# Conditioning path at start-up: q moved to VectorE, full-precision product for the score weights, first-chunk work redistributed across engines

A Trainium2 kernel in raw Bass, reviewed for correctness before it was run.

## The reference

~~~python
import numpy as np
import jax
import jax.numpy as jnp
def _softmax(x, axis=-1):
    return jax.nn.softmax(x, axis=axis)
def _gelu(x):
    return jax.nn.gelu(x, approximate=True)
def _silu(x):
    return jax.nn.silu(x)
def _sigmoid(x):
    return jax.nn.sigmoid(x)
def _layernorm(x, axis=-1, eps=1e-05):
    m = jnp.mean(x, axis=axis, keepdims=True)
    v = jnp.var(x, axis=axis, keepdims=True)
    return (x - m) / jnp.sqrt(v + eps)
def _scatter_add(tgt, idx, src, axis=0):
    return tgt.at[idx].add(src)
def _segment_sum(src, seg, n):
    return jax.ops.segment_sum(src, seg, n)
kernel_name = 'mk_cond_resid_d1_seqx_r2_7f8ea8'
def setup_inputs(seed: int=0):
    np.random.seed(seed)
    _w = jnp.asarray
    def _rec_inputs():
        import jax
        import jax.numpy as jnp
        _rk = jax.random.key(seed)
        x = -5.722e-05 + 0.9998 * jax.random.normal(jax.random.fold_in(_rk, 1), (2, 2048, 512), jnp.float32)
        _lenS = 2048 - jax.random.randint(jax.random.fold_in(_rk, 7), (2,), 0, max(1, 2048 // 4) + 1, jnp.int32)
        _lenS2 = 2048 - jax.random.randint(jax.random.fold_in(_rk, 8), (2,), 0, max(1, 2048 // 4) + 1, jnp.int32)
        cond_1024 = -0.0142567 + 1.00875 * jax.random.normal(jax.random.fold_in(_rk, 11), (2, 512), jnp.float32)
        return (x, cond_1024)
    x, cond_1024 = _rec_inputs()
    def _L0_cond_setup():
        import jax, jax.numpy as jnp
        import numpy as np
        MODEL_DIM = 512
        NUM_HEADS = 16
        HEAD_DIM = MODEL_DIM // NUM_HEADS
        BATCH = 16
        KEY_LEN = 2048
        key = jax.random.key(seed)
        ks = jax.random.split(key, 10)
        u = lambda k, shape: jax.random.uniform(k, shape, jnp.float32, -0.5, 0.5)
        return {'hidden_states': jax.random.normal(ks[0], (BATCH, 1, MODEL_DIM), jnp.float32), 'key_value_states': jax.random.normal(ks[1], (BATCH, KEY_LEN, MODEL_DIM), jnp.float32), 'Wq': u(ks[2], (MODEL_DIM, MODEL_DIM)), 'bq': u(ks[3], (MODEL_DIM,)), 'Wk': u(ks[4], (MODEL_DIM, MODEL_DIM)), 'bk': u(ks[5], (MODEL_DIM,)), 'Wv': u(ks[6], (MODEL_DIM, MODEL_DIM)), 'bv': u(ks[7], (MODEL_DIM,)), 'Wo': u(ks[8], (MODEL_DIM, MODEL_DIM)), 'bo': u(ks[9], (MODEL_DIM,))}
    _L0_cond_all = _L0_cond_setup()
    _L0_cond_in = {k: v for k, v in _L0_cond_all.items() if k in ('Wq', 'bq', 'Wk', 'bk', 'Wv', 'bv', 'Wo', 'bo')}
    del _L0_cond_all
    return {'x': x, 'cond_1024': cond_1024, 'L0_cond_Wq': _L0_cond_in['Wq'], 'L0_cond_bq': _L0_cond_in['bq'], 'L0_cond_Wk': _L0_cond_in['Wk'], 'L0_cond_bk': _L0_cond_in['bk'], 'L0_cond_Wv': _L0_cond_in['Wv'], 'L0_cond_bv': _L0_cond_in['bv'], 'L0_cond_Wo': _L0_cond_in['Wo'], 'L0_cond_bo': _L0_cond_in['bo']}
def reference(x, cond_1024, L0_cond_Wq, L0_cond_bq, L0_cond_Wk, L0_cond_bk, L0_cond_Wv, L0_cond_bv, L0_cond_Wo, L0_cond_bo):
    import jax
    import jax.numpy as jnp
    def _L0_cond_ref(hidden_states, key_value_states, Wq, bq, Wk, bk, Wv, bv, Wo, bo):
        import jax, jax.numpy as jnp
        import numpy as np
        MODEL_DIM = 512
        NUM_HEADS = 16
        HEAD_DIM = MODEL_DIM // NUM_HEADS
        BATCH = 16
        KEY_LEN = 2048
        B, K = (key_value_states.shape[0], key_value_states.shape[1])
        H, Dh = (NUM_HEADS, HEAD_DIM)
        q = hidden_states @ Wq.T + bq
        k = key_value_states @ Wk.T + bk
        v = key_value_states @ Wv.T + bv
        q = q.reshape(B, 1, H, Dh).transpose(0, 2, 1, 3)
        k = k.reshape(B, K, H, Dh).transpose(0, 2, 1, 3)
        v = v.reshape(B, K, H, Dh).transpose(0, 2, 1, 3)
        q = q / jnp.sqrt(jnp.asarray(Dh, q.dtype))
        scores = jnp.einsum('bhqd,bhkd->bhqk', q, k)[:, :, 0, :]
        attn = jnp.clip(scores, 0.0, 1.0)
        context = attn[..., None] * v
        context = context.transpose(0, 2, 1, 3).reshape(B, K, H * Dh)
        output = context @ Wo.T + bo
        return output
    x = x + _L0_cond_ref(cond_1024[:, None, :], x, L0_cond_Wq, L0_cond_bq, L0_cond_Wk, L0_cond_bk, L0_cond_Wv, L0_cond_bv, L0_cond_Wo, L0_cond_bo)
    return x
_drawn_inputs = setup_inputs
def setup_inputs(seed=0):
    import zlib
    import numpy as np
    out = dict(_drawn_inputs(seed))
    spreads = {}
    factors = {'L0_cond_bo': 5.945}
    for name, (base, spread) in spreads.items():
        noise = np.random.default_rng([zlib.crc32(name.encode()), seed]).standard_normal(out[name].shape)
        drawn = base * np.exp(spread * noise) if base else spread * noise
        out[name] = jnp.asarray(drawn.astype(out[name].dtype))
    for name, factor in factors.items():
        out[name] = (out[name] * factor).astype(out[name].dtype)
    return out
~~~

## The kernel before

This version passed the check below.

~~~python
from contextlib import ExitStack
import numpy as np
import concourse.bass as bass
from concourse import mybir
P = 128
BATCH = 2
LEN = 2048
D = 512
HEADS = 16
HEAD_DIM = D // HEADS
KT = D // P
MT = D // P
NT = D // P
ROWS = 512
PER_BATCH = LEN // ROWS
CHUNKS = BATCH * PER_BATCH
REP = P // HEADS
CHUNK = KT * ROWS
WARM_UP = 9
SCALE = float(HEAD_DIM) ** -0.5
ROW_HI, ROW_LO, ROW_SMALL = 0, HEADS, 2 * HEADS
C_SELECT = 0
C_SAME = C_SELECT + P
C_HEAD = C_SAME + P
C_LO = C_HEAD + HEADS
C_ALL = C_LO + 1
F32 = mybir.dt.float32
F32R = mybir.dt.float32r
ALU = mybir.AluOpType
ACT = mybir.ActivationFunctionType
def build(nc, x_t, wv_t, wo_t, wq_t, wk_t, cond_t, columns, constants, out_t):
    with ExitStack() as ctx:
        def sb(name, shape, dtype=F32):
            return ctx.enter_context(nc.sbuf_tensor(name, shape, dtype))
        def sem(name):
            return ctx.enter_context(nc.semaphore(name))
        x_all = sb("x_all", [P, CHUNKS * CHUNK])
        def staged(chunk):
            return x_all[:, chunk * CHUNK:(chunk + 1) * CHUNK].rearrange("p (t n) -> p t n", t=KT)
        wv_raw, wo_raw, wk_raw, wq_raw = (staged(c) for c in (4, 5, 6, 7))
        x_hi = sb("x_hi", [P, BATCH, KT, ROWS], F32R)
        x_lo = sb("x_lo", [P, BATCH, KT, ROWS], F32R)
        wv_hi = sb("wv_hi", [P, KT, D], F32R)
        wv_lo = sb("wv_lo", [P, KT, D], F32R)
        wo_hi = sb("wo_hi", [P, MT, D], F32R)
        wo_lo = sb("wo_lo", [P, MT, D], F32R)
        a_for_hi = sb("a_for_hi", [P, BATCH, KT, P], F32R)
        a_for_lo = sb("a_for_lo", [P, BATCH, KT, P], F32R)
        select = sb("select", [P, P], F32R)
        score_hi = sb("score_hi", [P, ROWS], F32R)
        score_parts = sb("score_parts", [P, ROWS], F32R)
        relu = sb("relu", [P, ROWS])
        attn = sb("attn", [P, ROWS])
        context = sb("context", [P, MT, ROWS])
        ctx_hi = sb("ctx_hi", [P, BATCH, MT, ROWS], F32R)
        ctx_lo = sb("ctx_lo", [P, BATCH, MT, ROWS], F32R)
        wq_hi, wq_lo = ctx_hi[:, 0, :, :], ctx_lo[:, 0, :, :]
        wk_hi, wk_lo = ctx_hi[:, 1, :, :], ctx_lo[:, 1, :, :]
        cond = sb("cond", [P, KT, BATCH])
        cond_parts = sb("cond_parts", [P, KT, 2, BATCH], F32R)
        warm = context[:, 0, :].bitcast(mybir.dt.bfloat16)
        cols = sb("cols", [P, 4, MT])
        const = sb("const", [P, C_ALL])
        q_sum = sb("q_sum", [P, MT, BATCH])
        q_heads = sb("q_heads", [P, MT, BATCH * HEADS])
        q_heads_parts = sb("q_heads_parts", [P, MT, 2, BATCH * HEADS], F32R)
        a_sum = sb("a_sum", [P, KT, BATCH, HEADS])
        bk_q = sb("bk_q", [P, MT, BATCH])
        c_score = sb("c_score", [P, BATCH])
        bq, bk, bv, bo = (cols[:, n, :] for n in range(4))
        def bank(name):
            return ctx.enter_context(nc.psum_tensor(name, [P, 512], F32))
        v_bank = [bank(f"v_bank{m}") for m in range(MT)]
        o_bank = [bank(f"o_bank{n}") for n in range(2)]
        s_bank = bank("s_bank")
        b_bank = bank("b_bank")
        q_psum = o_bank[0][:, 0:MT * 2 * BATCH].rearrange("p (m s b) -> p m s b", m=MT, s=2)
        c_psum = o_bank[0][:, 64:64 + MT * BATCH].rearrange("p (m b) -> p m b", m=MT)
        a_psum = o_bank[1][:, 0:KT * 2 * BATCH * HEADS].rearrange("p (k s n) -> p k s n", k=KT, s=2)
        wv_loaded = [sem(f"wv_loaded{k}") for k in range(KT)]
        x0_loaded = [sem(f"x0_loaded{k}") for k in range(KT)]
        small_loaded = sem("small_loaded")
        wq_loaded = [sem(f"wq_loaded{k}") for k in range(KT)]
        wk_loaded = [sem(f"wk_loaded{m}") for m in range(MT)]
        wo_loaded = sem("wo_loaded")
        x_loaded = sem("x_loaded")
        stored = sem("stored")
        wv_hi_ready, wv_lo_ready = sem("wv_hi_ready"), sem("wv_lo_ready")
        wo_hi_ready, wo_lo_ready = sem("wo_hi_ready"), sem("wo_lo_ready")
        warm_ready = sem("warm_ready")
        wq_hi_ready, wq_lo_ready = sem("wq_hi_ready"), sem("wq_lo_ready")
        wk_hi_ready, wk_lo_ready = sem("wk_hi_ready"), sem("wk_lo_ready")
        cond_hi_ready, cond_ready = sem("cond_hi_ready"), sem("cond_ready")
        q_done, q_half_ready, q_sum_ready, q_scaled = sem("q_done"), sem("q_half_ready"), sem("q_sum_ready"), sem("q_scaled")
        q_hi_ready, q_ready = sem("q_hi_ready"), sem("q_ready")
        a_half_ready, a_sum_ready = sem("a_half_ready"), sem("a_sum_ready")
        a_done, c_done = sem("a_done"), sem("c_done")
        zeros_ready, a_hi_ready, a_ready = sem("zeros_ready"), sem("a_hi_ready"), sem("a_ready")
        c_ready, select_ready = sem("c_ready"), sem("select_ready")
        x0_hi_ready = sem("x0_hi_ready")
        x_hi_ready = sem("x_hi_ready")
        x_lo_ready = sem("x_lo_ready")
        score_done, score_hi_ready, score_parts_ready = sem("score_done"), sem("score_hi_ready"), sem("score_parts_ready")
        spread_done, relu_ready, attn_ready = sem("spread_done"), sem("relu_ready"), sem("attn_ready")
        v_done, context_ready = sem("v_done"), sem("context_ready")
        ctx_hi_ready, ctx_lo_ready = sem("ctx_hi_ready"), sem("ctx_lo_ready")
        o_done, out_ready = sem("o_done"), sem("out_ready")
        def wait(eng, semaphore, count):
            if not isinstance(count, int) or count > 0:
                eng.wait_ge(semaphore, count)
        def x_chunk(c, first=0, tiles=KT):
            return x_all[:, bass.ds(c * CHUNK + first * ROWS, tiles * ROWS)]
        block = ctx.enter_context(nc.Block())
        @block.sync
        def _(sp):
            def x0_and_wv(k):
                sp.dma_start(x_chunk(0, k, 1), x_t[0, :, k * ROWS:(k + 1) * ROWS]).then_inc(x0_loaded[k], 16)
                sp.dma_start(wv_raw[:, k, :], wv_t[:, k, :]).then_inc(wv_loaded[k], 16)
            x0_and_wv(0)
            x0_and_wv(1)
            for to, of in ((cond[:, :, :], cond_t), (cols[:, :, :], columns), (const[:, :], constants)):
                sp.dma_start(to, of).then_inc(small_loaded, 16)
            for k in range(KT):
                sp.dma_start(wq_raw[:, k, :], wq_t[:, k, :]).then_inc(wq_loaded[k], 16)
            for m in range(MT):
                sp.dma_start(wk_raw[:, m, :], wk_t[:, m, :]).then_inc(wk_loaded[m], 16)
            x0_and_wv(2)
            x0_and_wv(3)
            sp.dma_start(x_chunk(1), x_t[1]).then_inc(x_loaded, 16)
            sp.dma_start(wo_raw, wo_t).then_inc(wo_loaded, 16)
            sp.wait_ge(wv_lo_ready, KT)
            sp.wait_ge(wo_lo_ready, MT)
            sp.wait_ge(wk_lo_ready, MT)
            sp.wait_ge(wq_lo_ready, KT)
            with sp.Fori(2, CHUNKS) as c:
                sp.wait_ge(x_loaded, 16 * c - 16)
                sp.dma_start(x_chunk(c), x_t[bass.ds(c, 1)].rearrange("a p n -> (a p) n")).then_inc(x_loaded, 16)
            with sp.Fori(0, CHUNKS - 1) as c:
                sp.wait_ge(out_ready, NT * c + NT)
                sp.dma_start(out_t[bass.ds(c, 1)].rearrange("a p n -> (a p) n"), x_chunk(c)).then_inc(stored, 16)
            for n in range(NT):
                sp.wait_ge(out_ready, NT * (CHUNKS - 1) + n + 1)
                sp.dma_start(out_t[CHUNKS - 1, :, n * ROWS:(n + 1) * ROWS], x_chunk(CHUNKS - 1, n, 1)).then_inc(stored, 16)
            sp.wait_ge(stored, 16 * (CHUNKS - 1 + NT))
        @block.tensor
        def _(pe):
            def product(out, w_hi, w_lo, y_hi, y_lo, first, last):
                pe.matmul(out, w_hi, y_hi, start=first, stop=False)
                pe.matmul(out, w_hi, y_lo, start=False, stop=False)
                return pe.matmul(out, w_lo, y_hi, start=False, stop=last)
            def value_tile(b, m, k):
                at = slice(m * P, (m + 1) * P)
                return product(v_bank[m][:, :], wv_hi[:, k, at], wv_lo[:, k, at],
                               x_hi[:, b, k, :], x_lo[:, b, k, :], k == 0, k == KT - 1)
            def scores(c, b):
                wait(pe, x_lo_ready, KT * c + KT)
                wait(pe, score_parts_ready, c)
                for k in range(KT):
                    pe.matmul(s_bank[:, :], a_for_hi[:, b, k, :], x_hi[:, b, k, :], start=k == 0, stop=False)
                    mm = pe.matmul(s_bank[:, :], a_for_lo[:, b, k, :], x_lo[:, b, k, :], start=False, stop=k == KT - 1)
                mm.then_inc(score_done, 1)
            def values(c, b, m):
                wait(pe, context_ready, MT * (c - 1) + m + 1)
                for k in range(KT):
                    mm = value_tile(b, m, k)
                mm.then_inc(v_done, 1)
            def spread(c):
                wait(pe, score_parts_ready, c + 1)
                wait(pe, relu_ready, c)
                pe.matmul(b_bank[:, :], select[:, :], score_parts[:, :], start=True, stop=True).then_inc(spread_done, 1)
            def outputs(c, b):
                if isinstance(c, int) and c == 0:
                    pe.wait_ge(wo_lo_ready, MT)
                wait(pe, ctx_lo_ready, MT * c + MT)
                for n in range(NT):
                    wait(pe, out_ready, NT * c + n - 1)
                    at = slice(n * P, (n + 1) * P)
                    for m in range(MT):
                        mm = product(o_bank[n % 2][:, :], wo_hi[:, m, at], wo_lo[:, m, at],
                                     ctx_hi[:, b, m, :], ctx_lo[:, b, m, :], m == 0, m == MT - 1)
                    mm.then_inc(o_done, 1)
            def step(c, b):
                scores(c, b)
                values(c, b, 0)
                spread(c)
                for m in range(1, MT):
                    values(c, b, m)
                outputs(c - 1, 1 - b)
            def first_values(k):
                pe.wait_ge(x0_hi_ready, k + 1)
                pe.wait_ge(wv_hi_ready, k + 1)
                at = [slice(m * P, (m + 1) * P) for m in range(MT)]
                for m in range(MT):
                    pe.matmul(v_bank[m][:, :], wv_hi[:, k, at[m]], x_hi[:, 0, k, :], start=k == 0, stop=False)
                pe.wait_ge(x_lo_ready, k + 1)
                for m in range(MT):
                    pe.matmul(v_bank[m][:, :], wv_hi[:, k, at[m]], x_lo[:, 0, k, :], start=False, stop=False)
                pe.wait_ge(wv_lo_ready, k + 1)
                for m in range(MT):
                    mm = pe.matmul(v_bank[m][:, :], wv_lo[:, k, at[m]], x_hi[:, 0, k, :], start=False, stop=k == KT - 1)
                    if k == KT - 1:
                        mm.then_inc(v_done, 1)
            def small_product(out, w_hi, w_lo, y_parts, first, last):
                pe.matmul(out, w_hi, y_parts, start=first, stop=False)
                return pe.matmul(out[:, 0, :], w_lo, y_parts[:, 0, :], start=False, stop=last)
            pe.wait_ge(warm_ready, 1)
            for _ in range(WARM_UP):
                pe.matmul(b_bank[:, :], warm[:, 0:P], warm[:, 0:ROWS], start=True, stop=True)
            first_values(0)
            first_values(1)
            pe.wait_ge(cond_ready, 1)
            pe.wait_ge(wq_hi_ready, KT)
            pe.wait_ge(wq_lo_ready, KT)
            for m in range(MT):
                at = slice(m * P, (m + 1) * P)
                for k in range(KT):
                    mm = small_product(q_psum[:, m, :, :], wq_hi[:, k, at], wq_lo[:, k, at], cond_parts[:, k, :, :],
                                       k == 0, k == KT - 1)
            mm.then_inc(q_done, 1)
            pe.wait_ge(q_ready, 1)
            pe.wait_ge(wk_hi_ready, MT)
            pe.wait_ge(wk_lo_ready, MT)
            for k in range(KT):
                at = slice(k * P, (k + 1) * P)
                for m in range(MT):
                    mm = small_product(a_psum[:, k, :, :], wk_hi[:, m, at], wk_lo[:, m, at], q_heads_parts[:, m, :, :],
                                       m == 0, m == MT - 1)
            mm.then_inc(a_done, 1)
            pe.matmul(c_psum, const[:, C_SAME:C_SAME + P], bk_q[:, :, :], start=True, stop=True).then_inc(c_done, 1)
            first_values(2)
            pe.wait_ge(x_lo_ready, KT)
            pe.wait_ge(a_ready, 3 * BATCH)
            scores(0, 0)
            first_values(3)
            pe.wait_ge(select_ready, 1)
            spread(0)
            pe.wait_ge(c_ready, 1)
            step(1, 1)
            with pe.Fori(0, PER_BATCH - 1) as i:
                for b in range(BATCH):
                    step(2 * i + 2 + b, b)
            outputs(CHUNKS - 1, 1)
        @block.scalar
        def _(act):
            def first_hi(k):
                act.wait_ge(x0_loaded[k], 16)
                nc.scalar.copy(x_hi[:, 0, k, :], x_chunk(0, k, 1)).then_inc(x0_hi_ready, 1)
                act.wait_ge(wv_loaded[k], 16)
                nc.scalar.copy(wv_hi[:, k, :], wv_raw[:, k, :]).then_inc(wv_hi_ready, 1)
            first_hi(0)
            first_hi(1)
            for k in range(KT):
                act.wait_ge(wq_loaded[k], 16)
                nc.scalar.copy(wq_hi[:, k, :], wq_raw[:, k, :]).then_inc(wq_hi_ready, 1)
            for m in range(MT):
                act.wait_ge(wk_loaded[m], 16)
                nc.scalar.copy(wk_hi[:, m, :], wk_raw[:, m, :]).then_inc(wk_hi_ready, 1)
            first_hi(2)
            first_hi(3)
            def hi_of_x(c, b):
                act.wait_ge(x_loaded, 16 * c)
                wait(act, v_done, MT * (c - 1))
                nc.scalar.copy(x_hi[:, b, :, :].rearrange("p k n -> p (k n)"), x_chunk(c)).then_inc(x_hi_ready, 1)
            def round_scores(c):
                wait(act, score_done, c + 1)
                wait(act, score_parts_ready, c)
                nc.scalar.copy(score_hi[:, :], s_bank[:, :]).then_inc(score_hi_ready, 1)
            def relu_scores(c, b):
                wait(act, spread_done, c + 1)
                wait(act, attn_ready, c)
                nc.scalar.activation(relu[:, :], b_bank[:, :], ACT.Relu, bias=c_score[:, b:b + 1]).then_inc(relu_ready, 1)
            def hi_of_context(c, b, m):
                wait(act, context_ready, MT * c + m + 1)
                if m == 0:
                    wait(act, o_done, NT * (c - 1))
                nc.scalar.copy(ctx_hi[:, b, m, :], context[:, m, :]).then_inc(ctx_hi_ready, 1)
            hi_of_x(1, 1)
            round_scores(0)
            act.wait_ge(c_ready, 1)
            relu_scores(0, 0)
            hi_of_context(0, 0, 0)
            round_scores(1)
            for m in range(1, MT):
                hi_of_context(0, 0, m)
            act.wait_ge(wo_loaded, 16)
            for m in range(MT):
                nc.scalar.copy(wo_hi[:, m, :], wo_raw[:, m, :]).then_inc(wo_hi_ready, 1)
            relu_scores(1, 1)
            for m in range(MT):
                hi_of_context(1, 1, m)
            with act.Fori(0, PER_BATCH - 1) as i:
                for b in range(BATCH):
                    c = 2 * i + 2 + b
                    hi_of_x(c, b)
                    round_scores(c)
                    relu_scores(c, b)
                    for m in range(MT):
                        hi_of_context(c, b, m)
        @block.gpsimd
        def _(pool):
            nc.gpsimd.memset(a_for_hi[:, :, :, :].bitcast(F32), 0.0).then_inc(zeros_ready, 1)
            nc.gpsimd.memset(a_for_lo[:, :, :, :].bitcast(F32), 0.0).then_inc(zeros_ready, 1)
            pool.wait_ge(small_loaded, 48)
            nc.gpsimd.tensor_copy(select[:, :], const[:, C_SELECT:C_SELECT + P]).then_inc(select_ready, 1)
        @block.vector
        def _(dve):
            def lo_part(to, of, hi):
                return nc.vector.tensor_tensor(to, of, hi.bitcast(F32), ALU.subtract)
            def first_lo(k):
                dve.wait_ge(x0_hi_ready, k + 1)
                lo_part(x_lo[:, 0, k, :], x_chunk(0, k, 1), x_hi[:, 0, k, :]).then_inc(x_lo_ready, 1)
                dve.wait_ge(wv_hi_ready, k + 1)
                lo_part(wv_lo[:, k, :], wv_raw[:, k, :], wv_hi[:, k, :]).then_inc(wv_lo_ready, 1)
            nc.vector.memset(context[:, 0, :], 0.0).then_inc(warm_ready, 1)
            first_lo(0)
            first_lo(1)
            dve.wait_ge(small_loaded, 48)
            nc.vector.tensor_copy(cond_parts[:, :, 0, :], cond[:, :, :]).then_inc(cond_hi_ready, 1)
            dve.wait_ge(cond_hi_ready, 1)
            lo_part(cond_parts[:, :, 1, :], cond[:, :, :], cond_parts[:, :, 0, :]).then_inc(cond_ready, 1)
            for k in range(KT):
                dve.wait_ge(wq_hi_ready, k + 1)
                lo_part(wq_lo[:, k, :], wq_raw[:, k, :], wq_hi[:, k, :]).then_inc(wq_lo_ready, 1)
            dve.wait_ge(q_done, 1)
            nc.vector.tensor_tensor(q_sum[:, :, :], q_psum[:, :, 0, :], bq.unsqueeze(2).to_broadcast([P, MT, BATCH]),
                                    ALU.add).then_inc(q_half_ready, 1)
            dve.wait_ge(q_half_ready, 1)
            nc.vector.tensor_tensor(q_sum[:, :, :], q_sum[:, :, :], q_psum[:, :, 1, :], ALU.add).then_inc(q_sum_ready, 1)
            dve.wait_ge(q_sum_ready, 1)
            nc.vector.scalar_tensor_tensor(
                out=q_heads[:, :, :].rearrange("p m (b h) -> p (m b) h", b=BATCH),
                in0=q_sum[:, :, :].rearrange("p m b -> p (m b)").unsqueeze(2).to_broadcast([P, MT * BATCH, HEADS]),
                scalar=SCALE, in1=const[:, C_HEAD:C_HEAD + HEADS].unsqueeze(1).to_broadcast([P, MT * BATCH, HEADS]),
                op0=ALU.mult, op1=ALU.mult).then_inc(q_scaled, 1)
            nc.vector.scalar_tensor_tensor(
                out=bk_q[:, :, :], in0=q_sum[:, :, :], scalar=SCALE,
                in1=bk.unsqueeze(2).to_broadcast([P, MT, BATCH]), op0=ALU.mult, op1=ALU.mult)
            dve.wait_ge(q_scaled, 1)
            nc.vector.tensor_copy(q_heads_parts[:, :, 0, :], q_heads[:, :, :]).then_inc(q_hi_ready, 1)
            dve.wait_ge(q_hi_ready, 1)
            lo_part(q_heads_parts[:, :, 1, :], q_heads[:, :, :], q_heads_parts[:, :, 0, :]).then_inc(q_ready, 1)
            for m in range(MT):
                dve.wait_ge(wk_hi_ready, m + 1)
                lo_part(wk_lo[:, m, :], wk_raw[:, m, :], wk_hi[:, m, :]).then_inc(wk_lo_ready, 1)
            first_lo(2)
            dve.wait_ge(a_done, 1)
            a_flat = a_sum[:, :, :, :].rearrange("p k b h -> p k (b h)")
            nc.vector.tensor_copy(a_flat, a_psum[:, :, 0, :]).then_inc(a_half_ready, 1)
            dve.wait_ge(a_half_ready, 1)
            nc.vector.tensor_tensor(a_flat, a_flat, a_psum[:, :, 1, :], ALU.add).then_inc(a_sum_ready, 1)
            dve.wait_ge(a_sum_ready, 1)
            dve.wait_ge(zeros_ready, 2)
            for b in range(BATCH):
                twice = a_sum[:, :, b, :].unsqueeze(2).to_broadcast([P, KT, 2, HEADS])
                for to in (a_for_hi, a_for_lo):
                    nc.vector.tensor_copy(to[:, b, :, ROW_HI:ROW_LO + HEADS].rearrange("p k (s h) -> p k s h", s=2),
                                          twice).then_inc(a_ready, 1)
                dve.wait_ge(a_ready, 3 * b + 1)
                lo_part(a_for_hi[:, b, :, ROW_SMALL:ROW_SMALL + HEADS], a_sum[:, :, b, :],
                        a_for_hi[:, b, :, ROW_HI:ROW_HI + HEADS]).then_inc(a_ready, 1)
            first_lo(3)
            dve.wait_ge(c_done, 1)
            nc.vector.tensor_reduce(c_score[:, :], c_psum.rearrange("p m b -> p b m"), mybir.AxisListType.X,
                                    ALU.add).then_inc(c_ready, 1)
            def split_scores(c):
                wait(dve, score_hi_ready, c + 1)
                wait(dve, spread_done, c)
                nc.vector.scalar_tensor_tensor(
                    out=score_parts[:, :], in0=score_hi[:, :].bitcast(F32), scalar=const[:, C_LO:C_LO + 1],
                    in1=s_bank[:, :], op0=ALU.mult, op1=ALU.add).then_inc(score_parts_ready, 1)
            def lo_of_context(c, b, m):
                wait(dve, ctx_hi_ready, MT * c + m + 1)
                lo_part(ctx_lo[:, b, m, :], context[:, m, :], ctx_hi[:, b, m, :]).then_inc(ctx_lo_ready, 1)
            def clip_scores(c):
                wait(dve, relu_ready, c + 1)
                nc.vector.tensor_scalar(attn[:, :], relu[:, :], 1.0, None, ALU.min).then_inc(attn_ready, 1)
                wait(dve, attn_ready, c + 1)
            def context_tile(c, b, m):
                wait(dve, v_done, MT * c + m + 1)
                nc.vector.scalar_tensor_tensor(
                    out=context[:, m, :], in0=v_bank[m][:, :], scalar=bv[:, m:m + 1], in1=attn[:, :],
                    op0=ALU.add, op1=ALU.mult).then_inc(context_ready, 1)
                if m >= 1:
                    lo_of_context(c, b, m - 1)
                if m == MT - 1:
                    lo_of_context(c, b, m)
            def step(c, b):
                split_scores(c)
                clip_scores(c)
                for m in range(MT):
                    context_tile(c, b, m)
            def add_output(c, n):
                wait(dve, o_done, NT * c + n + 1)
                x_tile = x_chunk(c, n, 1)
                nc.vector.scalar_tensor_tensor(
                    out=x_tile, in0=o_bank[n % 2][:, :], scalar=bo[:, n:n + 1], in1=x_tile,
                    op0=ALU.add, op1=ALU.add).then_inc(out_ready, 1)
            def lo_of_x(c, b, first, tiles):
                wait(dve, x_hi_ready, c)
                lo_part(x_lo[:, b, first:first + tiles, :], x_chunk(c, first, tiles),
                        x_hi[:, b, first:first + tiles, :]).then_inc(x_lo_ready, tiles)
            split_scores(0)
            lo_of_x(1, 1, 0, KT)
            clip_scores(0)
            context_tile(0, 0, 0)
            context_tile(0, 0, 1)
            split_scores(1)
            context_tile(0, 0, 2)
            context_tile(0, 0, 3)
            for m in range(MT):
                dve.wait_ge(wo_hi_ready, m + 1)
                lo_part(wo_lo[:, m, :], wo_raw[:, m, :], wo_hi[:, m, :]).then_inc(wo_lo_ready, 1)
            clip_scores(1)
            for m in range(MT):
                context_tile(1, 1, m)
            with dve.Fori(0, PER_BATCH - 1) as i:
                for b in range(BATCH):
                    c = 2 * i + 2 + b
                    add_output(c - 2, 0)
                    lo_of_x(c, b, 0, KT // 2)
                    add_output(c - 2, 1)
                    lo_of_x(c, b, KT // 2, KT // 2)
                    for n in range(2, NT):
                        add_output(c - 2, n)
                    step(c, b)
            for c in (CHUNKS - 2, CHUNKS - 1):
                for n in range(NT):
                    add_output(c, n)
def constant_columns():
    const = np.zeros((P, C_ALL), np.float32)
    p = np.arange(P)
    head = p // REP
    for first in (ROW_HI, ROW_LO, ROW_SMALL):
        const[first:first + HEADS, C_SELECT:C_SELECT + P] = np.arange(HEADS)[:, None] == head[None, :]
    const[:, C_SAME:C_SAME + P] = head[:, None] == head[None, :]
    const[:, C_HEAD:C_HEAD + HEADS] = head[:, None] == np.arange(HEADS)[None, :]
    const[ROW_LO:ROW_LO + HEADS, C_LO] = -1.0
    return const
def by_value_tile(w):
    w = w.reshape(HEADS, MT, REP, *w.shape[1:])
    return np.moveaxis(w, 1, 2).reshape(P, MT, *w.shape[3:])
def kernel(x, cond_1024, L0_cond_Wq, L0_cond_bq, L0_cond_Wk, L0_cond_bk, L0_cond_Wv, L0_cond_bv, L0_cond_Wo,
           L0_cond_bo):
    import concourse.bacc as bacc
    from concourse.bass_utils import run_bass_kernel_spmd
    x, cond, Wq, bq, Wk, bk, Wv, bv, Wo, bo = (
        np.asarray(a) for a in (x, cond_1024, L0_cond_Wq, L0_cond_bq, L0_cond_Wk, L0_cond_bk, L0_cond_Wv,
                                L0_cond_bv, L0_cond_Wo, L0_cond_bo))
    def in_by_out(w):
        w = by_value_tile(w).reshape(P, MT, KT, P)
        return w.transpose(3, 2, 1, 0).reshape(P, KT, D)
    laid = {
        "x_t": x.reshape(BATCH, PER_BATCH, ROWS, KT, P).transpose(1, 0, 4, 3, 2).reshape(CHUNKS, P, CHUNK),
        "wv_t": in_by_out(Wv),
        "wo_t": by_value_tile(Wo.T),
        "wq_t": in_by_out(Wq),
        "wk_t": by_value_tile(Wk),
        "cond_t": cond.reshape(BATCH, KT, P).transpose(2, 1, 0),
        "columns": np.stack([by_value_tile(bq), by_value_tile(bk), by_value_tile(bv), bo.reshape(NT, P).T], axis=1),
        "constants": constant_columns(),
    }
    laid = {name: np.ascontiguousarray(a) for name, a in laid.items()}
    nc = bacc.Bacc("TRN2", target_bir_lowering=False, num_devices=1)
    ins = [nc.dram_tensor(name, a.shape, mybir.dt.from_np(a.dtype), kind="ExternalInput").ap()
           for name, a in laid.items()]
    out = nc.dram_tensor("out_t", (CHUNKS, P, CHUNK), F32, kind="ExternalOutput").ap()
    build(nc, *ins, out)
    r = run_bass_kernel_spmd(nc, [laid], core_ids=[0])
    out = r.results[0]["out_t"].reshape(PER_BATCH, BATCH, P, NT, ROWS)
    return out.transpose(1, 0, 4, 3, 2).reshape(BATCH, LEN, D)
~~~

## The change

The change shortens the start-up before the steady loop. The query is computed on VectorE as row products of `wq_raw` with a broadcast `cond`. The score weights then come from plain fp32 matmuls of `wk_raw` with `q_heads`, so neither weight needs a hi/lo split. Those small matmuls are threaded between the value matmuls of `first_values(2, ...)` to keep TensorE busy. Half of the first chunk's low parts move to GpSimd.

~~~diff
--- before.py
+++ after.py
@@ -15,8 +15,9 @@
 PER_BATCH = LEN // ROWS
 CHUNKS = BATCH * PER_BATCH
 REP = P // HEADS
 CHUNK = KT * ROWS
+A_AHEAD = 4
 WARM_UP = 9
 SCALE = float(HEAD_DIM) ** -0.5
 ROW_HI, ROW_LO, ROW_SMALL = 0, HEADS, 2 * HEADS
 C_SELECT = 0
@@ -27,9 +28,9 @@
 F32 = mybir.dt.float32
 F32R = mybir.dt.float32r
 ALU = mybir.AluOpType
 ACT = mybir.ActivationFunctionType
-def build(nc, x_t, wv_t, wo_t, wq_t, wk_t, cond_t, columns, constants, out_t):
+def build(nc, x_t, wv_t, wo_t, wq_t, wk_t, cond_rows, columns, constants, out_t):
     with ExitStack() as ctx:
         def sb(name, shape, dtype=F32):
             return ctx.enter_context(nc.sbuf_tensor(name, shape, dtype))
         def sem(name):
@@ -53,19 +54,16 @@
         attn = sb("attn", [P, ROWS])
         context = sb("context", [P, MT, ROWS])
         ctx_hi = sb("ctx_hi", [P, BATCH, MT, ROWS], F32R)
         ctx_lo = sb("ctx_lo", [P, BATCH, MT, ROWS], F32R)
-        wq_hi, wq_lo = ctx_hi[:, 0, :, :], ctx_lo[:, 0, :, :]
-        wk_hi, wk_lo = ctx_hi[:, 1, :, :], ctx_lo[:, 1, :, :]
-        cond = sb("cond", [P, KT, BATCH])
-        cond_parts = sb("cond_parts", [P, KT, 2, BATCH], F32R)
+        cond = sb("cond", [P, BATCH, D])
+        q_product = sb("q_product", [P, D])
         warm = context[:, 0, :].bitcast(mybir.dt.bfloat16)
         cols = sb("cols", [P, 4, MT])
         const = sb("const", [P, C_ALL])
+        q_raw = sb("q_raw", [P, MT, BATCH])
         q_sum = sb("q_sum", [P, MT, BATCH])
         q_heads = sb("q_heads", [P, MT, BATCH * HEADS])
-        q_heads_parts = sb("q_heads_parts", [P, MT, 2, BATCH * HEADS], F32R)
-        a_sum = sb("a_sum", [P, KT, BATCH, HEADS])
         bk_q = sb("bk_q", [P, MT, BATCH])
         c_score = sb("c_score", [P, BATCH])
         bq, bk, bv, bo = (cols[:, n, :] for n in range(4))
         def bank(name):
@@ -73,32 +71,29 @@
         v_bank = [bank(f"v_bank{m}") for m in range(MT)]
         o_bank = [bank(f"o_bank{n}") for n in range(2)]
         s_bank = bank("s_bank")
         b_bank = bank("b_bank")
-        q_psum = o_bank[0][:, 0:MT * 2 * BATCH].rearrange("p (m s b) -> p m s b", m=MT, s=2)
-        c_psum = o_bank[0][:, 64:64 + MT * BATCH].rearrange("p (m b) -> p m b", m=MT)
-        a_psum = o_bank[1][:, 0:KT * 2 * BATCH * HEADS].rearrange("p (k s n) -> p k s n", k=KT, s=2)
+        a_psum = o_bank[1][:, 0:KT * BATCH * HEADS].rearrange("p (k n) -> p k n", k=KT)
+        c_psum = o_bank[0][:, 0:MT * BATCH].rearrange("p (m b) -> p m b", m=MT)
         wv_loaded = [sem(f"wv_loaded{k}") for k in range(KT)]
         x0_loaded = [sem(f"x0_loaded{k}") for k in range(KT)]
+        cond_loaded = sem("cond_loaded")
         small_loaded = sem("small_loaded")
-        wq_loaded = [sem(f"wq_loaded{k}") for k in range(KT)]
-        wk_loaded = [sem(f"wk_loaded{m}") for m in range(MT)]
+        wq_loaded = [sem(f"wq_loaded{m}") for m in range(MT)]
+        wk_loaded = sem("wk_loaded")
         wo_loaded = sem("wo_loaded")
         x_loaded = sem("x_loaded")
         stored = sem("stored")
         wv_hi_ready, wv_lo_ready = sem("wv_hi_ready"), sem("wv_lo_ready")
         wo_hi_ready, wo_lo_ready = sem("wo_hi_ready"), sem("wo_lo_ready")
         warm_ready = sem("warm_ready")
-        wq_hi_ready, wq_lo_ready = sem("wq_hi_ready"), sem("wq_lo_ready")
-        wk_hi_ready, wk_lo_ready = sem("wk_hi_ready"), sem("wk_lo_ready")
-        cond_hi_ready, cond_ready = sem("cond_hi_ready"), sem("cond_ready")
-        q_done, q_half_ready, q_sum_ready, q_scaled = sem("q_done"), sem("q_half_ready"), sem("q_sum_ready"), sem("q_scaled")
-        q_hi_ready, q_ready = sem("q_hi_ready"), sem("q_ready")
-        a_half_ready, a_sum_ready = sem("a_half_ready"), sem("a_sum_ready")
+        q_raw_ready, q_sum_ready, q_ready = sem("q_raw_ready"), sem("q_sum_ready"), sem("q_ready")
         a_done, c_done = sem("a_done"), sem("c_done")
         zeros_ready, a_hi_ready, a_ready = sem("zeros_ready"), sem("a_hi_ready"), sem("a_ready")
         c_ready, select_ready = sem("c_ready"), sem("select_ready")
         x0_hi_ready = sem("x0_hi_ready")
+        x0_lo_ready = sem("x0_lo_ready")
+        x0_lo_rest_ready = sem("x0_lo_rest_ready")
         x_hi_ready = sem("x_hi_ready")
         x_lo_ready = sem("x_lo_ready")
         score_done, score_hi_ready, score_parts_ready = sem("score_done"), sem("score_hi_ready"), sem("score_parts_ready")
         spread_done, relu_ready, attn_ready = sem("spread_done"), sem("relu_ready"), sem("attn_ready")
@@ -117,22 +112,21 @@
                 sp.dma_start(x_chunk(0, k, 1), x_t[0, :, k * ROWS:(k + 1) * ROWS]).then_inc(x0_loaded[k], 16)
                 sp.dma_start(wv_raw[:, k, :], wv_t[:, k, :]).then_inc(wv_loaded[k], 16)
             x0_and_wv(0)
             x0_and_wv(1)
-            for to, of in ((cond[:, :, :], cond_t), (cols[:, :, :], columns), (const[:, :], constants)):
+            sp.dma_start(cond[:, :, :], cond_rows.unsqueeze(0).to_broadcast([P, BATCH, D])).then_inc(cond_loaded, 16)
+            for m in range(MT):
+                sp.dma_start(wq_raw[:, m, :], wq_t[:, m, :]).then_inc(wq_loaded[m], 16)
+            for to, of in ((cols[:, :, :], columns), (const[:, :], constants)):
                 sp.dma_start(to, of).then_inc(small_loaded, 16)
-            for k in range(KT):
-                sp.dma_start(wq_raw[:, k, :], wq_t[:, k, :]).then_inc(wq_loaded[k], 16)
-            for m in range(MT):
-                sp.dma_start(wk_raw[:, m, :], wk_t[:, m, :]).then_inc(wk_loaded[m], 16)
+            sp.dma_start(wk_raw, wk_t).then_inc(wk_loaded, 16)
             x0_and_wv(2)
             x0_and_wv(3)
             sp.dma_start(x_chunk(1), x_t[1]).then_inc(x_loaded, 16)
             sp.dma_start(wo_raw, wo_t).then_inc(wo_loaded, 16)
             sp.wait_ge(wv_lo_ready, KT)
             sp.wait_ge(wo_lo_ready, MT)
-            sp.wait_ge(wk_lo_ready, MT)
-            sp.wait_ge(wq_lo_ready, KT)
+            sp.wait_ge(a_done, 1)
             with sp.Fori(2, CHUNKS) as c:
                 sp.wait_ge(x_loaded, 16 * c - 16)
                 sp.dma_start(x_chunk(c), x_t[bass.ds(c, 1)].rearrange("a p n -> (a p) n")).then_inc(x_loaded, 16)
             with sp.Fori(0, CHUNKS - 1) as c:
@@ -152,9 +146,9 @@
                 at = slice(m * P, (m + 1) * P)
                 return product(v_bank[m][:, :], wv_hi[:, k, at], wv_lo[:, k, at],
                                x_hi[:, b, k, :], x_lo[:, b, k, :], k == 0, k == KT - 1)
             def scores(c, b):
-                wait(pe, x_lo_ready, KT * c + KT)
+                wait(pe, x_lo_ready, KT * c)
                 wait(pe, score_parts_ready, c)
                 for k in range(KT):
                     pe.matmul(s_bank[:, :], a_for_hi[:, b, k, :], x_hi[:, b, k, :], start=k == 0, stop=False)
                     mm = pe.matmul(s_bank[:, :], a_for_lo[:, b, k, :], x_lo[:, b, k, :], start=False, stop=k == KT - 1)
@@ -185,54 +179,51 @@
                 spread(c)
                 for m in range(1, MT):
                     values(c, b, m)
                 outputs(c - 1, 1 - b)
-            def first_values(k):
+            def first_values(k, between=()):
+                between = iter(between)
+                at = [slice(m * P, (m + 1) * P) for m in range(MT)]
                 pe.wait_ge(x0_hi_ready, k + 1)
                 pe.wait_ge(wv_hi_ready, k + 1)
-                at = [slice(m * P, (m + 1) * P) for m in range(MT)]
                 for m in range(MT):
                     pe.matmul(v_bank[m][:, :], wv_hi[:, k, at[m]], x_hi[:, 0, k, :], start=k == 0, stop=False)
-                pe.wait_ge(x_lo_ready, k + 1)
+                    a_product(next(between, None))
+                if k < KT // 2:
+                    pe.wait_ge(x0_lo_ready, k + 1)
+                else:
+                    pe.wait_ge(x0_lo_rest_ready, k - KT // 2 + 1)
                 for m in range(MT):
                     pe.matmul(v_bank[m][:, :], wv_hi[:, k, at[m]], x_lo[:, 0, k, :], start=False, stop=False)
+                    a_product(next(between, None))
                 pe.wait_ge(wv_lo_ready, k + 1)
                 for m in range(MT):
                     mm = pe.matmul(v_bank[m][:, :], wv_lo[:, k, at[m]], x_hi[:, 0, k, :], start=False, stop=k == KT - 1)
                     if k == KT - 1:
                         mm.then_inc(v_done, 1)
-            def small_product(out, w_hi, w_lo, y_parts, first, last):
-                pe.matmul(out, w_hi, y_parts, start=first, stop=False)
-                return pe.matmul(out[:, 0, :], w_lo, y_parts[:, 0, :], start=False, stop=last)
+                    a_product(next(between, None))
+            def a_product(tiles):
+                if tiles is not None:
+                    k, m = tiles
+                    mm = pe.matmul(a_psum[:, k, :], wk_raw[:, m, k * P:(k + 1) * P], q_heads[:, m, :],
+                                   start=m == 0, stop=m == MT - 1)
+                    if (k, m) == a_tiles[-1]:
+                        mm.then_inc(a_done, 1)
+            a_tiles = [(k, m) for k in range(KT) for m in range(MT)]
             pe.wait_ge(warm_ready, 1)
             for _ in range(WARM_UP):
                 pe.matmul(b_bank[:, :], warm[:, 0:P], warm[:, 0:ROWS], start=True, stop=True)
             first_values(0)
             first_values(1)
-            pe.wait_ge(cond_ready, 1)
-            pe.wait_ge(wq_hi_ready, KT)
-            pe.wait_ge(wq_lo_ready, KT)
-            for m in range(MT):
-                at = slice(m * P, (m + 1) * P)
-                for k in range(KT):
-                    mm = small_product(q_psum[:, m, :, :], wq_hi[:, k, at], wq_lo[:, k, at], cond_parts[:, k, :, :],
-                                       k == 0, k == KT - 1)
-            mm.then_inc(q_done, 1)
-            pe.wait_ge(q_ready, 1)
-            pe.wait_ge(wk_hi_ready, MT)
-            pe.wait_ge(wk_lo_ready, MT)
-            for k in range(KT):
-                at = slice(k * P, (k + 1) * P)
-                for m in range(MT):
-                    mm = small_product(a_psum[:, k, :, :], wk_hi[:, m, at], wk_lo[:, m, at], q_heads_parts[:, m, :, :],
-                                       m == 0, m == MT - 1)
-            mm.then_inc(a_done, 1)
+            pe.wait_ge(wk_loaded, 16)
+            pe.wait_ge(q_ready, 2)
+            for tiles in a_tiles[:A_AHEAD]:
+                a_product(tiles)
+            first_values(2, a_tiles[A_AHEAD:])
             pe.matmul(c_psum, const[:, C_SAME:C_SAME + P], bk_q[:, :, :], start=True, stop=True).then_inc(c_done, 1)
-            first_values(2)
-            pe.wait_ge(x_lo_ready, KT)
+            first_values(3)
             pe.wait_ge(a_ready, 3 * BATCH)
             scores(0, 0)
-            first_values(3)
             pe.wait_ge(select_ready, 1)
             spread(0)
             pe.wait_ge(c_ready, 1)
             step(1, 1)
@@ -248,14 +239,8 @@
                 act.wait_ge(wv_loaded[k], 16)
                 nc.scalar.copy(wv_hi[:, k, :], wv_raw[:, k, :]).then_inc(wv_hi_ready, 1)
             first_hi(0)
             first_hi(1)
-            for k in range(KT):
-                act.wait_ge(wq_loaded[k], 16)
-                nc.scalar.copy(wq_hi[:, k, :], wq_raw[:, k, :]).then_inc(wq_hi_ready, 1)
-            for m in range(MT):
-                act.wait_ge(wk_loaded[m], 16)
-                nc.scalar.copy(wk_hi[:, m, :], wk_raw[:, m, :]).then_inc(wk_hi_ready, 1)
             first_hi(2)
             first_hi(3)
             def hi_of_x(c, b):
                 act.wait_ge(x_loaded, 16 * c)
@@ -299,67 +284,60 @@
         @block.gpsimd
         def _(pool):
             nc.gpsimd.memset(a_for_hi[:, :, :, :].bitcast(F32), 0.0).then_inc(zeros_ready, 1)
             nc.gpsimd.memset(a_for_lo[:, :, :, :].bitcast(F32), 0.0).then_inc(zeros_ready, 1)
-            pool.wait_ge(small_loaded, 48)
+            pool.wait_ge(small_loaded, 32)
             nc.gpsimd.tensor_copy(select[:, :], const[:, C_SELECT:C_SELECT + P]).then_inc(select_ready, 1)
+            for k in range(KT // 2, KT):
+                pool.wait_ge(x0_hi_ready, k + 1)
+                nc.gpsimd.tensor_tensor(x_lo[:, 0, k, :], x_chunk(0, k, 1), x_hi[:, 0, k, :].bitcast(F32),
+                                        ALU.subtract).then_inc(x0_lo_rest_ready, 1)
         @block.vector
         def _(dve):
             def lo_part(to, of, hi):
                 return nc.vector.tensor_tensor(to, of, hi.bitcast(F32), ALU.subtract)
             def first_lo(k):
-                dve.wait_ge(x0_hi_ready, k + 1)
-                lo_part(x_lo[:, 0, k, :], x_chunk(0, k, 1), x_hi[:, 0, k, :]).then_inc(x_lo_ready, 1)
+                if k < KT // 2:
+                    dve.wait_ge(x0_hi_ready, k + 1)
+                    lo_part(x_lo[:, 0, k, :], x_chunk(0, k, 1), x_hi[:, 0, k, :]).then_inc(x0_lo_ready, 1)
                 dve.wait_ge(wv_hi_ready, k + 1)
                 lo_part(wv_lo[:, k, :], wv_raw[:, k, :], wv_hi[:, k, :]).then_inc(wv_lo_ready, 1)
             nc.vector.memset(context[:, 0, :], 0.0).then_inc(warm_ready, 1)
             first_lo(0)
             first_lo(1)
-            dve.wait_ge(small_loaded, 48)
-            nc.vector.tensor_copy(cond_parts[:, :, 0, :], cond[:, :, :]).then_inc(cond_hi_ready, 1)
-            dve.wait_ge(cond_hi_ready, 1)
-            lo_part(cond_parts[:, :, 1, :], cond[:, :, :], cond_parts[:, :, 0, :]).then_inc(cond_ready, 1)
-            for k in range(KT):
-                dve.wait_ge(wq_hi_ready, k + 1)
-                lo_part(wq_lo[:, k, :], wq_raw[:, k, :], wq_hi[:, k, :]).then_inc(wq_lo_ready, 1)
-            dve.wait_ge(q_done, 1)
-            nc.vector.tensor_tensor(q_sum[:, :, :], q_psum[:, :, 0, :], bq.unsqueeze(2).to_broadcast([P, MT, BATCH]),
-                                    ALU.add).then_inc(q_half_ready, 1)
-            dve.wait_ge(q_half_ready, 1)
-            nc.vector.tensor_tensor(q_sum[:, :, :], q_sum[:, :, :], q_psum[:, :, 1, :], ALU.add).then_inc(q_sum_ready, 1)
+            dve.wait_ge(cond_loaded, 16)
+            for m in range(MT):
+                dve.wait_ge(wq_loaded[m], 16)
+                for b in range(BATCH):
+                    nc.vector.tensor_tensor_reduce(
+                        q_product[:, :], wq_raw[:, m, :], cond[:, b, :], 1.0, 0.0, ALU.mult, ALU.add,
+                        q_raw[:, m, b:b + 1]).then_inc(q_raw_ready, 1)
+            dve.wait_ge(small_loaded, 32)
+            dve.wait_ge(q_raw_ready, MT * BATCH)
+            nc.vector.tensor_tensor(q_sum[:, :, :], q_raw[:, :, :], bq.unsqueeze(2).to_broadcast([P, MT, BATCH]),
+                                    ALU.add).then_inc(q_sum_ready, 1)
             dve.wait_ge(q_sum_ready, 1)
             nc.vector.scalar_tensor_tensor(
                 out=q_heads[:, :, :].rearrange("p m (b h) -> p (m b) h", b=BATCH),
                 in0=q_sum[:, :, :].rearrange("p m b -> p (m b)").unsqueeze(2).to_broadcast([P, MT * BATCH, HEADS]),
                 scalar=SCALE, in1=const[:, C_HEAD:C_HEAD + HEADS].unsqueeze(1).to_broadcast([P, MT * BATCH, HEADS]),
-                op0=ALU.mult, op1=ALU.mult).then_inc(q_scaled, 1)
+                op0=ALU.mult, op1=ALU.mult).then_inc(q_ready, 1)
             nc.vector.scalar_tensor_tensor(
                 out=bk_q[:, :, :], in0=q_sum[:, :, :], scalar=SCALE,
-                in1=bk.unsqueeze(2).to_broadcast([P, MT, BATCH]), op0=ALU.mult, op1=ALU.mult)
-            dve.wait_ge(q_scaled, 1)
-            nc.vector.tensor_copy(q_heads_parts[:, :, 0, :], q_heads[:, :, :]).then_inc(q_hi_ready, 1)
-            dve.wait_ge(q_hi_ready, 1)
-            lo_part(q_heads_parts[:, :, 1, :], q_heads[:, :, :], q_heads_parts[:, :, 0, :]).then_inc(q_ready, 1)
-            for m in range(MT):
-                dve.wait_ge(wk_hi_ready, m + 1)
-                lo_part(wk_lo[:, m, :], wk_raw[:, m, :], wk_hi[:, m, :]).then_inc(wk_lo_ready, 1)
+                in1=bk.unsqueeze(2).to_broadcast([P, MT, BATCH]), op0=ALU.mult, op1=ALU.mult).then_inc(q_ready, 1)
             first_lo(2)
+            first_lo(3)
             dve.wait_ge(a_done, 1)
-            a_flat = a_sum[:, :, :, :].rearrange("p k b h -> p k (b h)")
-            nc.vector.tensor_copy(a_flat, a_psum[:, :, 0, :]).then_inc(a_half_ready, 1)
-            dve.wait_ge(a_half_ready, 1)
-            nc.vector.tensor_tensor(a_flat, a_flat, a_psum[:, :, 1, :], ALU.add).then_inc(a_sum_ready, 1)
-            dve.wait_ge(a_sum_ready, 1)
             dve.wait_ge(zeros_ready, 2)
+            a_by_batch = a_psum.rearrange("p k (b h) -> p k b h", b=BATCH)
             for b in range(BATCH):
-                twice = a_sum[:, :, b, :].unsqueeze(2).to_broadcast([P, KT, 2, HEADS])
+                twice = a_by_batch[:, :, b, :].unsqueeze(2).to_broadcast([P, KT, 2, HEADS])
                 for to in (a_for_hi, a_for_lo):
                     nc.vector.tensor_copy(to[:, b, :, ROW_HI:ROW_LO + HEADS].rearrange("p k (s h) -> p k s h", s=2),
                                           twice).then_inc(a_ready, 1)
                 dve.wait_ge(a_ready, 3 * b + 1)
-                lo_part(a_for_hi[:, b, :, ROW_SMALL:ROW_SMALL + HEADS], a_sum[:, :, b, :],
+                lo_part(a_for_hi[:, b, :, ROW_SMALL:ROW_SMALL + HEADS], a_by_batch[:, :, b, :],
                         a_for_hi[:, b, :, ROW_HI:ROW_HI + HEADS]).then_inc(a_ready, 1)
-            first_lo(3)
             dve.wait_ge(c_done, 1)
             nc.vector.tensor_reduce(c_score[:, :], c_psum.rearrange("p m b -> p b m"), mybir.AxisListType.X,
                                     ALU.add).then_inc(c_ready, 1)
             def split_scores(c):
@@ -452,11 +430,11 @@
     laid = {
         "x_t": x.reshape(BATCH, PER_BATCH, ROWS, KT, P).transpose(1, 0, 4, 3, 2).reshape(CHUNKS, P, CHUNK),
         "wv_t": in_by_out(Wv),
         "wo_t": by_value_tile(Wo.T),
-        "wq_t": in_by_out(Wq),
+        "wq_t": by_value_tile(Wq),
         "wk_t": by_value_tile(Wk),
-        "cond_t": cond.reshape(BATCH, KT, P).transpose(2, 1, 0),
+        "cond_rows": cond,
         "columns": np.stack([by_value_tile(bq), by_value_tile(bk), by_value_tile(bv), bo.reshape(NT, P).T], axis=1),
         "constants": constant_columns(),
     }
     laid = {name: np.ascontiguousarray(a) for name, a in laid.items()}
~~~

## The check

The check is the build for the chip, then a run in the instruction-level simulator with its race detector on. The run must end, and the outputs must be finite and agree with the reference within bounds. The ways it can end:

A. it passes
B. a data race: two accesses to the same memory (SBUF, PSUM or DRAM) that nothing orders, a PSUM bank conflict among them
C. a semaphore race: a wait that different increments can meet, or an increment or clear that is not ordered with a wait and can change what the wait sees
D. deadlock or hang: instructions wait on each other for ever, whether the build finds the cycle, the simulator stops, or the run times out
E. NaN or inf turns up in an output or on the way
F. wrong values: finite, but they differ from the reference by more than the check allows
G. a read of memory that was never written or still holds another tile's data, or an access out of bounds
H. the build refuses the kernel: no space, an operand or instruction that the hardware rules do not allow, or a check of the builder such as low-precision accumulation
I. the chip stops the program with an error

## The review, before the run

**Staged weights overwritten by x (chunks 4 to 7).** SP now gates the reload with `sp.wait_ge(a_done, 1)` in place of the two lo-part waits.
- `wk_raw` is read only by `a_product`, and `a_done` rides on the last of those in PE order. `a_tiles` has 16 entries: 4 go ahead, and the other 12 fill the 3·MT = 12 slots of `first_values(2, ...)`. None is dropped, so the increment is emitted.
- `wq_raw` is read only by the eight VectorE reduces. PE waits `q_ready` 2, which VectorE raises after `q_raw_ready, MT * BATCH`. The reload is ordered transitively.
- `wv_raw` and `wo_raw` keep their old gates.

**x_lo counts.** Chunk 0 no longer raises `x_lo_ready`, and `scores` now waits `KT * c`.
- Chunk 1 adds 4 and every later chunk adds 2+2, so the total at chunk 7 is 28, which equals 4·7.
- For chunk 0, `x0_lo_ready` reaches 2 from VectorE and `x0_lo_rest_ready` reaches 2 from GpSimd. PE waits for both totals inside `first_values` before `scores(0, 0)`.

**x_hi/x_lo reuse by chunk 2.** `scores(0, 0)` now follows `first_values(3)`, so `v_done` reaches 4 before the score matmuls read `x_hi[:, 0]`. The wait `v_done, MT * (c - 1)` in `hi_of_x(2)` no longer covers that read. ScalarE has already passed `round_scores(0)`, which waits `score_done` 1, so the overwrite is still ordered. VectorE's `x_lo` rewrite follows through `x_hi_ready`.

**PSUM.**
- `a_psum` is in `o_bank[1]` and `c_psum` in `o_bank[0]`, so VectorE's reads of `a_psum` never share a bank with the `c_psum` matmul.
- The four `a_psum` groups run one after another (k outer, m inner). A later `start` clears written bits only of groups already finished, and the interleaved value matmuls are in other banks.
- The first output matmuls come after `a_ready` 6 and `c_ready`.
- The subtract into `ROW_SMALL` takes one PSUM input and one SBUF input, which is legal.

**Same-engine reads on VectorE.** `q_raw`, `q_sum` and `a_for_hi` each have a semaphore wait before the dependent read: `q_raw_ready` 8, `q_sum_ready` 1, and `a_ready` 3b+1.

**Deadlock.** VectorE runs `first_lo(2)` and `first_lo(3)` before it waits for `a_done`, so PE gets `wv_lo_ready` 3 and 4. GpSimd waits only on loads and on ScalarE copies, and ScalarE's early copies wait only on loads. No cycle was found.

**Loads.** `small_loaded` is now two DMAs, and both waiters use 32. `cond`, each `wq` tile and `wk` have their own semaphores.

**Layout.** `by_value_tile(Wq)` puts row head·32 + m·8 + r at partition head·8 + r. That matches `bq`, `bk` and `wk_t`. `a_product` contracts those rows and leaves input features on partitions, as before.

**Space.** SBUF sums to about 196.8 kB per partition. This is just over 192 KiB, but the Trainium skill's SBUF page gives about 208 KiB usable on trn2. PSUM still uses eight banks.

**Numerics.** The q reduction and `a_psum` are fp32 throughout. `x - x_hi` on GpSimd is the same subtraction.

**Least trusted place.** `q_product` is a throwaway output written by eight consecutive `tensor_tensor_reduce` instructions with no wait between them. It is never read, so only write-after-write on one engine is at stake. The Trainium skill's VectorE page reports stale same-engine reads, and describes the queue as in order with a drain after each op, so the writes should land in order. The earlier version already repeats unsynchronised writes to `b_bank` on PE in its warm-up, though that does not prove the detector treats VectorE alike. Two smaller builder risks are the positional arguments of `tensor_tensor_reduce` and the F32R output of the GpSimd subtract. The existing `select` copy already writes F32R from GpSimd.

Chances: A 68%, B 15%, C 1%, D 2%, E 1%, F 4%, G 1%, H 7%, I 1%.

Forecast: A

## The result

The version failed with a data race.

~~~text
RaceCondition: Single-core race (core 0)
WRITE(q_product) without proper synchronization with prior op WRITE(q_product) which is DVE instruction #6, but this WRITE is only synchronized with DVE instructions through #0.
Prior Instruction I-851 : DVE TENSOR_TENSOR_REDUCE wait:S[wq_loaded0]>=16 out=[dt.float32@q_product_set:[[512, 128], [1, 512]], dt.float32@q_raw_set:[[8, 128], [1, 1]]] in=[dt.float32@x_all_set+14336:[[16384, 128], [1, 512]], dt.float32@cond_set:[[1024, 128], [1, 512]], 0, 1] isa_opcode=174 verify=True op_name=TENSOR_TENSOR_REDUCE rd1_en=True subdim=0 shape=CustomDveShape.TTSS imm2=0.0 row=1 perf_max=0 stateful=False 
Current Instruction I-852 : DVE TENSOR_TENSOR_REDUCE out=[dt.float32@q_product_set:[[512, 128], [1, 512]], dt.float32@q_raw_set+1:[[8, 128], [1, 1]]] in=[dt.float32@x_all_set+14336:[[16384, 128], [1, 512]], dt.float32@cond_set+512:[[1024, 128], [1, 512]], 0, 1] isa_opcode=174 verify=True op_name=TENSOR_TENSOR_REDUCE rd1_en=True subdim=0 shape=CustomDveShape.TTSS imm2=0.0 row=1 perf_max=0 stateful=False 
~~~

## The repair

A later version passed the same check. Against the failing version:

~~~diff
--- before.py
+++ after.py
@@ -56,7 +56,7 @@
         ctx_hi = sb("ctx_hi", [P, BATCH, MT, ROWS], F32R)
         ctx_lo = sb("ctx_lo", [P, BATCH, MT, ROWS], F32R)
         cond = sb("cond", [P, BATCH, D])
-        q_product = sb("q_product", [P, D])
+        q_product = sb("q_product", [P, BATCH, D])
         warm = context[:, 0, :].bitcast(mybir.dt.bfloat16)
         cols = sb("cols", [P, 4, MT])
         const = sb("const", [P, C_ALL])
@@ -308,8 +308,10 @@
             for m in range(MT):
                 dve.wait_ge(wq_loaded[m], 16)
                 for b in range(BATCH):
+                    if m >= 1:
+                        dve.wait_ge(q_raw_ready, BATCH * (m - 1) + b + 1)
                     nc.vector.tensor_tensor_reduce(
-                        q_product[:, :], wq_raw[:, m, :], cond[:, b, :], 1.0, 0.0, ALU.mult, ALU.add,
+                        q_product[:, b, :], wq_raw[:, m, :], cond[:, b, :], 1.0, 0.0, ALU.mult, ALU.add,
                         q_raw[:, m, b:b + 1]).then_inc(q_raw_ready, 1)
             dve.wait_ge(small_loaded, 32)
             dve.wait_ge(q_raw_ready, MT * BATCH)
~~~

## Which parts matter

Each of these was run through the same check:

- only the part of the repair at lines 59 to 59 (from `q_product = sb("q_product", [P, D])`) of the failing version: was refused by the build ("AssertionError: custom_op TENSOR_TENSOR_REDUCE: free size mismatch: AP[0] has 512 elements per partition, AP[1] has 1024 elements per partition /   line 445, in kernel: build(nc, *ins, out) /   line 294, in build: @block.vector")
- only the part of the repair at lines 311 to 312 (from `nc.vector.tensor_tensor_reduce(`) of the failing version: was refused by the build ("IndexError: too many indices for AP: access pattern is 2-dimensional, but 3 were indexed /   line 447, in kernel: build(nc, *ins, out) /   line 294, in build: @block.vector")

## Why

**The fault.** The new VectorE query code makes eight row products, MT·BATCH = 4·2, and each writes its elementwise result to the same scratch tile:

`nc.vector.tensor_tensor_reduce(q_product[:, :], wq_raw[:, m, :], cond[:, b, :], ..., q_raw[:, m, b:b + 1]).then_inc(q_raw_ready, 1)`

Of the two outputs, only the `q_raw` column differs from trip to trip. The waits in the loop are `dve.wait_ge(wq_loaded[m], 16)` on a DMA and nothing else. The increments of `q_raw_ready` are first consumed after the loop, by `dve.wait_ge(q_raw_ready, MT * BATCH)`. So no wait stands between two successive writes of `q_product[:, :]`.

**How the message arises.** The prior instruction waits on `wq_loaded0`, reads `cond_set` at offset 0 and writes `q_raw_set` at offset 0, which is m = 0, b = 0. The current one reads `cond_set+512` and writes `q_raw_set+1`, which is m = 0, b = 1. It is therefore the very first repeat that is refused.

Five VectorE operations precede the loop: the memset of `context`, then two low parts each in `first_lo(0)` and `first_lo(1)`. The first reduce is the sixth, which fits "DVE instruction #6". "Synchronized with DVE instructions through #0" fits as well. Every wait VectorE has passed so far is on a load or on a ScalarE copy. Those copies wait only on loads, and SP has issued the loads without waiting for VectorE. No completion of a VectorE instruction has come back to VectorE by then.

The `q_raw` outputs are not part of the conflict, since each reduce writes its own column.

**The repair.** It has two parts that work together.
- `q_product = sb("q_product", [P, BATCH, D])` with `q_product[:, b, :]` gives each b its own slot, so (m, 0) and (m, 1) no longer overlap.
- `if m >= 1: dve.wait_ge(q_raw_ready, BATCH * (m - 1) + b + 1)` orders the reuse of a slot. The previous writer of slot b is (m−1, b), and its increment is number BATCH·(m−1)+b+1. Trip (1, 0) waits for 1, (1, 1) for 2, and (3, 1) for 6.

All increments come from VectorE in order, so the count names the right predecessor and leaves one other reduce in flight. The repair creates a real order and does not hide the race from the detector. It changes no output value, because nothing reads `q_product`.

**What the partial runs show.** Neither part builds alone. The declaration alone leaves a 512-element operand against a 1024-element output. The loop part alone indexes a two-dimensional tile with three indices. These runs show that the two parts depend on each other in shape. They do not separate the effect of the wait from that of the second slot.

By the code, two slots without the wait would still race at (1, 0) against (0, 0) (not run). Keeping one tile and waiting for `q_raw_ready` to reach BATCH·m + b before each reduce after the first should also satisfy the detector, at the price of serialising the reduces (not run).

The rest of the change has nothing to do with the fault: the `a_done` gate, the new `x_lo` counts, the fp32 score product, the interleaved matmuls and the GpSimd low parts. The repair leaves all of it as it was, and the repaired version passed.

## On a chip

Probably only the checker objects: nothing in the code reads `q_product`, and the `q_raw` columns are disjoint and waited for before use, so no order of these writes can change an output. The Trainium skill's page "VectorE: DVE Perf Modes" says the drain after each op is a start-to-start gap and not a data-visibility fence, so the same missing wait could do harm if the rewritten tile were read. No chip run is shown.

## The review in hindsight

The review found the exact place and called it the least trusted: "`q_product` is a throwaway output written by eight consecutive `tensor_tensor_reduce` instructions with no wait between them." It then chose A and gave B 15%.

The step that went wrong is that the page "describes the queue as in order with a drain after each op, so the writes should land in order". That same page says the drain is not a data-visibility fence. The argument also answers whether values can go wrong, while the check asks whether anything the detector counts orders the two accesses. Being never read does not exempt a write.

The comparison with `b_bank` was between two engines. The page on PSUM says matmuls start and complete in program order. Nothing printed before the run shows that the detector gives VectorE the same allowance, as the review itself conceded.

The code gave evidence against the forecast. In the version that passed, VectorE's rewritten buffers all have a wait that leads back to their earlier write. `attn` has `wait(dve, attn_ready, c + 1)`, and `score_parts` has `wait(dve, spread_done, c)`. `context` is reached again only after `v_done` or `ctx_hi_ready`. `q_product` was the one tile without such a wait.

The other semaphore counts and orderings it worked through agree with the repaired version, which kept them and passed.

## What to carry to other kernels

When a reduction that also writes an elementwise output is put in a loop, treat the scratch output as a real buffer: for this check, two overlapping writes to it from one VectorE queue need between them a wait that covers the completion of the first, or an explicit drain, even if nobody reads it. List each part of a tile that more than one trip writes and find the wait that covers the previous write; an increment consumed only after the loop orders nothing inside it. Rotating slots moves the reuse distance, and the wait must then reach at least the increment of the last writer of that same slot.
